# A change to a kernel

A Trainium2 kernel in raw Bass. Each change is traced through the code before it is run; then its result is given, and at the end why.

## The kernel

This version passes the check below. Lines that stand in the diff are not repeated here, as marked.

~~~python
from contextlib import ExitStack
import concourse.bass as bass
from concourse import mybir
F32 = mybir.dt.float32
F32R = mybir.dt.float32r
I32 = mybir.dt.int32
# ... lines 7 to 41 stand in the diff
    GROUPS = NF // FEATS
    RING = 6
    SPLIT = 3
    QUARTERS = 4
    SLOTS = P // QUARTERS
    ROWS_Q = P // QUARTERS
    NB = 2
    BATCH_G = ROWS_Q // NB
    WRAP = DELTAS
    WIDE = NF + WRAP
# ... lines 52 to 61 stand in the diff
        def pb(name, shape):
            return ctx.enter_context(nc.psum_tensor(name, shape, F32))
        def sem(name):
            return ctx.enter_context(nc.semaphore(name))
        w1_high = sb("w1_high", [P, CHUNKS, HID1], F32R)
        w1_low = sb("w1_low", [P, CHUNKS, HID1], F32R)
        w2_high = sb("w2_high", [P, C1, HID2], F32R)
        w2_low = sb("w2_low", [P, C1, HID2], F32R)
        b1_sb = sb("b1_sb", [P, C1])
        b2_rows = sb("b2_rows", [P, HID2])
        w3_rows = sb("w3_rows", [P, HID2])
        identity = sb("identity", [P, P])
        w_stage = sb("w_stage", [P, STAGES, HID1])
        idx = sb("idx", [P, TILES, NF], I32)
        gathered = sb("gathered", [P, RING, FEATS, D])
        emb = [sb(f"emb_{k}", [P, P, NF]) for k in range(2)]
# ... lines 78 to 85 stand in the diff
        hid1 = sb("hid1", [P, HID1])
        hid1_t = hid1[:].rearrange("p (c b) -> p c b", c=C1)
        hid1_high = sb("hid1_high", [P, C1, P], F32R)
# ... lines 89 to 130 stand in the diff
        bias2_done = sem("bias2_done")
        y_ready = sem("y_ready")
# ... lines 133 to 161 stand in the diff
            def load_weight(n):
                kind, c, rows = STAGED[n]
                wait(sp, w_low_done, n - STAGES + 1)
                slot = n % STAGES
                if kind == "w1" and c < NF:
                    src, dst = w_dense[c * P:(c + 1) * P, :], w_stage[:, slot, :]
                elif kind == "w1":
                    src = w_pairs[pair_base[c - NF]:pair_base[c - NF] + rows, :]
                    dst = w_stage[0:rows, slot, :]
                else:
# ... lines 172 to 223 stand in the diff
            pool.wait_ge(ids_loaded[0], 16)
            for t in range(TILES):
                if t == 1:
                    pool.wait_ge(ids_loaded[1], 16)
                for g in range(GROUPS):
                    slot = ring_slot(t, g)
                    wait(pool, group_transposed, t * GROUPS + g - RING + 1)
                    for k in range(FEATS):
                        f = g * FEATS + k
                        pool.indirect_dma_start(
# ... lines 234 to 244 stand in the diff
                kind, c, rows = STAGED[n]
                slot = n % STAGES
                act.wait_ge(w_loaded[slot], (n // STAGES + 1) * 16)
                if kind == "w1":
                    dst, src = w1_high[0:rows, c, :], w_stage[0:rows, slot, :]
                else:
                    dst = w2_high[:, c:c + 2, :].rearrange("p c n -> p (c n)")
                    src = w_stage[:, slot, :]
                nc.scalar.activation(dst, src, ACT.Copy).then_inc(w_high_done, 1)
# ... lines 254 to 267 stand in the diff
                        weight_high(n)
                act.wait_ge(group_transposed, t * GROUPS + g + 1)
                if t == LAST and g == GROUPS - 1:
                    copy_whole(t, g)
                    copy_high(t, g)
# ... lines 273 to 291 stand in the diff
                    nc.scalar.activation(hid1_t[:, c, :], p_hid1_t[:, c, :], ACT.Relu,
                                         bias=b1_sb[:, c:c + 1]).then_inc(hid1_relu_done, 1)
# ... lines 294 to 334 stand in the diff
            def weight_low(n):
                kind, c, rows = STAGED[n]
                slot = n % STAGES
                dve.wait_ge(w_high_done, n + 1)
                if kind == "w1":
                    dst, src = w1_low[0:rows, c, :], w_stage[0:rows, slot, :]
                    high = w1_high[:].bitcast(F32)[0:rows, c, :]
                else:
                    dst = w2_low[:, c:c + 2, :].rearrange("p c n -> p (c n)")
                    src = w_stage[:, slot, :]
                    high = w2_high[:].bitcast(F32)[:, c:c + 2, :].rearrange("p c n -> p (c n)")
                nc.vector.tensor_tensor(dst, src, high, ALU.subtract).then_inc(w_low_done, 1)
            def group_low(t, g):
                s = t * GROUPS + g
                if t == 0:
                    for n in range(FEATS * g, FEATS * (g + 1)):
# ... lines 351 to 369 stand in the diff
                nc.vector.tensor_copy(hid1[:], p_hid1[t % 2][:]).then_inc(hid1_copied, 1)
# ... lines 371 to 382 stand in the diff
                half = HID1 // 2
                for h in range(2):
                    nc.vector.tensor_copy(hid1[:, h * half:(h + 1) * half],
                                          p_hid1[t % 2][:, h * half:(h + 1) * half]).then_inc(hid1_copied, 1)
            def last_hid1_split(t):
                dve.wait_ge(hid2_done, t)
                for c in range(C1):
                    dve.wait_ge(hid1_relu_done, t * C1 + c + 1)
                    nc.vector.tensor_copy(hid1_high[:, c, :], hid1_t[:, c, :]).then_inc(hid1_high_done, 1)
                    dve.wait_ge(hid1_high_done, t + 1 + c)
                    nc.vector.tensor_tensor(hid1_low[:, c, :], hid1_t[:, c, :], hid1_high_f32[:, c, :],
                                            ALU.subtract).then_inc(hid1_low_done, 1)
            def layer3(t):
                dve.wait_ge(hid2_done, t + 1)
# ... lines 397 to 449 stand in the diff
            def three_passes(dst, high, low, w_high, w_low, start, stop):
                nc.tensor.matmul(dst, high, w_high, start=start, stop=False)
                nc.tensor.matmul(dst, high, w_low, start=False, stop=False)
                return nc.tensor.matmul(dst, low, w_high, start=False, stop=stop)
            def layer1_group(t, g, par, first=False):
                s = t * GROUPS + g
                if g == 0:
                    wait(pe, hid1_copied, t - 1)
                pe.wait_ge(group_low_done, s + 1)
                for k in range(FEATS):
                    f = g * FEATS + k
                    if first:
                        pe.wait_ge(w_low_done, f + 1)
                    last = three_passes(p_hid1[par][:], emb_high[:, g % SPLIT, k, :], emb_low[:, g % SPLIT, k, :],
# ... lines 464 to 476 stand in the diff
                wait(pe, hid1_relu_done, t * C1)
                for c in range(C1):
                    last = nc.tensor.transpose(p_hid1_t[:, c, :], hid1[:, c * P:(c + 1) * P], identity[:])
                last.then_inc(hid1_transposed, 1)
            def last_transpose_hid1(t):
                for half in range(2):
                    pe.wait_ge(hid1_copied, t + 1 + half)
                    for c in range(half * C1 // 2, (half + 1) * C1 // 2):
                        last = nc.tensor.transpose(last_hid1_t[half][:, c, :], hid1[:, c * P:(c + 1) * P],
                                                   identity[:])
                    last.then_inc(hid1_transposed, 1)
            def layer2(t, by_chunk=False):
                wait(pe, bias2_done, t)
                for c in range(C1):
                    if by_chunk or c == 0:
                        pe.wait_ge(hid1_low_done, t + 1 + c)
                    last = three_passes(p_hid2[:, 0:HID2], hid1_high[:, c, :], hid1_low[:, c, :],
                                        w2_high[:, c, :], w2_low[:, c, :], c == 0, c == C1 - 1)
                last.then_inc(hid2_done, 1)
            def pair_products(t, par, calls):
# ... lines 497 to 551 stand in the diff
                layer2(t, by_chunk=True)
            pe.wait_ge(identity_loaded, 16)
            pe.wait_ge(zeroed, 1)
# ... lines 555 to 561 stand in the diff
                    tile(2 * i + 2 + k, k)
            tile(LAST - 1, 0)
            last_tile(LAST, 1)
N_TABLES = 27
def kernel(**inputs):
    import numpy as np
    import concourse.bacc as bacc
    from concourse.bass_utils import run_bass_kernel_spmd
# ... lines 570 to 582 stand in the diff
        "w3": np.asarray(inputs["W_top3"]).reshape(-1),
        "eye": np.eye(P, dtype=np.float32),
    }
    for f in range(N_TABLES):
        arrays[f"tbl_{f}"] = np.asarray(inputs[f"tbl_{f}"])
    arrays = {k + "_dram": np.ascontiguousarray(v) for k, v in arrays.items()}
# ... lines 589 to 595 stand in the diff
~~~

## The check

Each version is built for the chip and then run in the instruction-level simulator with its race detector on. The run must end, and the outputs must be finite and agree with the reference within bounds. A version can fail by a data race, a semaphore race, a deadlock, NaN or inf, wrong values, a read of memory that it has not written, or a refusal by the build. The simulator fills memory that was never written with NaN and refuses most reads of bytes that still belong to an earlier tile.

## Change 1, to the kernel above

~~~diff
--- before.py
+++ after.py
@@ -7,35 +7,33 @@
 ACT = mybir.ActivationFunctionType
 ALU = mybir.AluOpType
 P = 128
-def pair_layout(features, ctx_rows):
+def pair_layout(features):
     deltas = (features - 1) // 2
     per_chunk = features // 3
     first_pair = features * P
     first_ctx = first_pair + features * (features - 1) // 2
-    room = P - per_chunk * deltas
-    ctx_in_chunk = [min(room, ctx_rows), ctx_rows - min(room, ctx_rows), 0]
-    rows, taken = [], 0
+    rows = []
     for c in range(3):
-        rows.append([first_ctx + taken + k for k in range(ctx_in_chunk[c])])
-        taken += ctx_in_chunk[c]
         for i in range(c * per_chunk, (c + 1) * per_chunk):
             for delta in range(1, deltas + 1):
                 a, b = sorted((i, (i + delta) % features))
-                rows[c].append(first_pair + a * features - a * (a + 1) // 2 + b - a - 1)
-    return rows, ctx_in_chunk
-def dlrm_tower(nc, ids, tables, ctx_t, w_dense, w_pairs, b1_t, w2, b2, w3, eye, out):
+                rows.append(first_pair + a * features - a * (a + 1) // 2 + b - a - 1)
+            rows.append(first_ctx + i)
+    return rows
+def dlrm_tower(nc, ids, tables, ctx_rows, w_dense, w_pairs, b1_t, w2, b2, w3, eye, out):
     B, NF = ids.shape
     D = tables[0].shape[1]
     HID1 = w_dense.shape[1]
     HID2 = w2.shape[1]
     TILES = B // P
-    CTX = ctx_t.shape[0]
+    CTX = ctx_rows.shape[1]
     assert D == P and B % P == 0 and TILES % 2 == 0 and TILES >= 6 and NF == 27
     assert HID1 == 512 and HID2 <= 512 and HID1 % P == 0
-    pair_rows, ctx_in_chunk = pair_layout(NF, CTX)
     DELTAS = (NF - 1) // 2
     ROWS_I = NF // 3
-    K_PAIR = [len(r) for r in pair_rows]
+    assert CTX == NF
+    ROW = DELTAS + 1
+    K_PAIR = ROWS_I * ROW
     CHUNKS = NF + 3
     C1 = HID1 // P
     FEATS = 3
@@ -52,10 +50,11 @@
     STAGES = 6
     CALLS = 8
     PER_CALL = ROWS_Q // CALLS
+    SEQUENCE = [0, 1, 2, 3, 4, 5, "pairs", 6, 7, 8]
+    STEPS = len(SEQUENCE)
     ids_t = ids.rearrange("(t p) f -> p t f", p=P)
+    ctx_t = ctx_rows.rearrange("(t p) n -> p t n", p=P)
     out_t = out.rearrange("(t p) o -> t p o", p=P)
-    pairs_d = nc.dram_tensor("pairs_dram", [QUARTERS, SLOTS, WIDE, ROWS_Q], F32, kind="Internal")
-    pairs_rows = pairs_d.ap().rearrange("s r c g -> (s r) c g")
     with ExitStack() as ctx:
         def sb(name, shape, dt=F32):
             return ctx.enter_context(nc.sbuf_tensor(name, shape, dt))
@@ -78,8 +77,9 @@
         emb_high = sb("emb_high", [P, SPLIT, FEATS, P], F32R)
         emb_low = sb("emb_low", [P, SPLIT, FEATS, P], F32R)
         emb_high_f32 = emb_high[:].bitcast(F32)
-        prod = sb("prod", [P, NF, ROWS_Q])
-        inter = sb("inter", [P, 3, P])
+        ctx_sb = sb("ctx_sb", [P, TILES, CTX])
+        products = sb("products", [P, WIDE, ROWS_Q])
+        pairs = sb("pairs", [P, NF, ROW])
         inter_high = sb("inter_high", [P, 3, P], F32R)
         inter_low = sb("inter_low", [P, 3, P], F32R)
         inter_high_f32 = inter_high[:].bitcast(F32)
@@ -89,42 +89,37 @@
         hid1_low = sb("hid1_low", [P, C1, P], F32R)
         hid1_high_f32 = hid1_high[:].bitcast(F32)
         hid2 = sb("hid2", [P, HID2])
-        y = sb("y", [P, 2, 1])
+        y = sb("y", [P, TILES, 1])
         p_hid1 = [pb(f"p_hid1_{k}", [P, HID1]) for k in range(2)]
         p_group = [pb(f"p_group_{k}", [P, 4, P]) for k in range(2)]
-        p_prod = [pb(f"p_prod_{k}", [P, 512]) for k in range(2)]
+        p_prod = pb("p_prod", [P, NB, 512])
         p_hid1_t = pb("p_hid1_t", [P, C1, P])
         p_hid2 = pb("p_hid2", [P, 512])
-        last_hid1_t = [p_hid1_t, p_group[0]]
+        last_hid1_t = [p_hid1_t, p_group[1]]
         identity_loaded = sem("identity_loaded")
         consts_loaded = sem("consts_loaded")
         w_loaded = [sem(f"w_loaded_{k}") for k in range(STAGES)]
         ids_loaded = [sem(f"ids_loaded_{k}") for k in range(2)]
         group_gathered = [sem(f"group_gathered_{k}") for k in range(RING)]
-        prod_stored = sem("prod_stored")
-        wrap_stored = sem("wrap_stored")
-        ctx_loaded = sem("ctx_loaded")
-        pairs_loaded = sem("pairs_loaded")
-        last_chunk_loaded = [sem(f"last_chunk_{c}_loaded") for c in range(3)]
-        last_quarter_loaded = sem("last_quarter_loaded")
         y_stored = sem("y_stored")
         group_transposed = sem("group_transposed")
         group_used = sem("group_used")
-        prod_bank_done = sem("prod_bank_done")
+        products_done = sem("products_done")
+        pairs_transposed = sem("pairs_transposed")
         hid1_done = sem("hid1_done")
         hid1_transposed = sem("hid1_transposed")
         hid2_done = sem("hid2_done")
         w_high_done = sem("w_high_done")
         group_high_done = sem("group_high_done")
         group_copied = sem("group_copied")
-        prod_copied_act = sem("prod_copied_act")
         inter_high_done = sem("inter_high_done")
         hid1_relu_done = sem("hid1_relu_done")
         hid1_high_done = sem("hid1_high_done")
         zeroed = sem("zeroed")
         w_low_done = sem("w_low_done")
         group_low_done = sem("group_low_done")
-        prod_copied_dve = sem("prod_copied_dve")
+        rows_done = sem("rows_done")
+        pairs_placed = sem("pairs_placed")
         inter_low_done = sem("inter_low_done")
         hid1_copied = sem("hid1_copied")
         hid1_low_done = sem("hid1_low_done")
@@ -133,29 +128,23 @@
         def wait(eng, s, value):
             if not isinstance(value, int) or value > 0:
                 eng.wait_ge(s, value)
-        W1_CHUNKS = [("w1", c, P if c < NF else K_PAIR[c - NF]) for c in range(CHUNKS)]
+        W1_CHUNKS = [("w1", c, P if c < NF else K_PAIR) for c in range(CHUNKS)]
         W2_PAIRS = [("w2", c, P) for c in range(0, C1, 2)]
         STAGED = W1_CHUNKS + W2_PAIRS
-        pair_base = [sum(K_PAIR[:c]) for c in range(3)]
-        CTX_DMAS = sum(1 for n in ctx_in_chunk if n)
-        PAIR_DMAS = 3 * QUARTERS
-        LAST_ORDER = (1, 0, 2)
+        pair_base = [c * K_PAIR for c in range(3)]
         LAST = TILES - 1
-        CONSTS = 3
+        CONSTS = 4
         def ring_slot(t, g):
             return (t * GROUPS + g) % RING
-        def bank_of(t, g):
-            return p_group[(t * GROUPS + g) % 2][:, 0:FEATS, :]
-        def product_copy(b):
-            src = p_prod[b][:, 0:BATCH_G * NF].rearrange("p (g c) -> p g c", c=NF)
-            return prod[:, :, b * BATCH_G:(b + 1) * BATCH_G].rearrange("p c g -> p g c"), src
-        def load_pairs(eng, c, loaded, quarters=range(QUARTERS)):
-            for s in quarters:
-                lo, i0 = ctx_in_chunk[c], c * ROWS_I
-                src = bass.AP(pairs_d, ((s * SLOTS + i0) * WIDE + i0 + 1) * ROWS_Q,
-                              [[(WIDE + 1) * ROWS_Q, ROWS_I], [ROWS_Q, DELTAS], [1, ROWS_Q]])
-                eng.dma_start(inter[lo:lo + ROWS_I * DELTAS, c, s * ROWS_Q:(s + 1) * ROWS_Q],
-                              src).then_inc(loaded, 16)
+        def bank_of(g):
+            return p_group[SEQUENCE.index(g) % 2][:, 0:FEATS, :]
+        pairs_bank = p_group[SEQUENCE.index("pairs") % 2][:, 0:3, :]
+        last_pairs_bank = [p_group[0][:, 0, :], p_prod[:, 0, 0:P], p_prod[:, 1, 0:P]]
+        def steps(first_tile=0):
+            return [(t, n) for t in range(first_tile, TILES) for n in SEQUENCE if t or n != "pairs"]
+        def chunk_columns(c):
+            return pairs[:, c * ROWS_I:(c + 1) * ROWS_I, :].rearrange("p i n -> p (i n)")
+        diagonals = bass.AP(products, ROWS_Q, [[WIDE * ROWS_Q, P], [ROWS_Q + 1, NF], [ROWS_Q, DELTAS]])
         block = ctx.enter_context(nc.Block())
         @block.sync
         def _(sp):
@@ -172,52 +161,22 @@
                     src = w2.rearrange("(c p) n -> p c n", p=P)[:, c:c + 2, :]
                     dst = w_stage[:, slot, :].rearrange("p (c n) -> p c n", c=2)
                 sp.dma_start(dst, src).then_inc(w_loaded[slot], 16)
-            def load_ctx(t):
-                wait(sp, inter_low_done, t)
-                k = 0
-                for c in range(3):
-                    n = ctx_in_chunk[c]
-                    if n:
-                        sp.dma_start(inter[0:n, c, :],
-                                     ctx_t[k:k + n, t * P:(t + 1) * P]).then_inc(ctx_loaded, 16)
-                        k += n
-            def store_products(t):
-                sp.wait_ge(prod_copied_act, t + 1)
-                sp.wait_ge(prod_copied_dve, t + 1)
-                wait(sp, pairs_loaded, t * (PAIR_DMAS * 16))
-                sp.dma_start(pairs_rows[:, 0:NF, :], prod[:]).then_inc(prod_stored, 16)
-                sp.dma_start(pairs_rows[:, NF:WIDE, :], prod[:, 0:WRAP, :]).then_inc(wrap_stored, 16)
             def store_y(t):
                 sp.wait_ge(y_ready, t + 1)
-                sp.dma_start(out_t[t], y[:, t % 2, :]).then_inc(y_stored, 16)
+                sp.dma_start(out_t[t], y[:, t, :]).then_inc(y_stored, 16)
             sp.dma_start(idx[:, 0:1, :], ids_t[:, 0:1, :]).then_inc(ids_loaded[0], 16)
             sp.dma_start(identity[:], eye).then_inc(identity_loaded, 16)
             for n in range(STAGES):
                 load_weight(n)
             sp.dma_start(idx[:, 1:TILES, :], ids_t[:, 1:TILES, :]).then_inc(ids_loaded[1], 16)
+            sp.dma_start(ctx_sb[:], ctx_t).then_inc(consts_loaded, 16)
             sp.dma_start(b1_sb[:], b1_t).then_inc(consts_loaded, 16)
             sp.dma_start(b2_rows[:], b2.partition_broadcast(P)).then_inc(consts_loaded, 16)
             sp.dma_start(w3_rows[:], w3.partition_broadcast(P)).then_inc(consts_loaded, 16)
             for n in range(STAGES, len(STAGED)):
                 load_weight(n)
-            sp.wait_ge(zeroed, 1)
-            for t in range(LAST):
-                load_ctx(t)
-                store_products(t)
-                sp.wait_ge(prod_stored, (t + 1) * 16)
-                sp.wait_ge(wrap_stored, (t + 1) * 16)
-                for c in range(3):
-                    load_pairs(sp, c, pairs_loaded)
-                if t > 0:
-                    store_y(t - 1)
-            load_ctx(LAST)
-            store_products(LAST)
-            sp.wait_ge(prod_stored, TILES * 16)
-            sp.wait_ge(wrap_stored, TILES * 16)
-            load_pairs(sp, 1, last_chunk_loaded[1])
-            load_pairs(sp, 2, last_chunk_loaded[2], range(QUARTERS - 1))
-            store_y(LAST - 1)
-            store_y(LAST)
+            for t in range(TILES):
+                store_y(t)
             sp.wait_ge(y_stored, TILES * 16)
         @block.gpsimd
         def _(pool):
@@ -234,11 +193,6 @@
                             gathered[:, slot, k, :], None, tables[f],
                             bass.IndirectOffsetOnAxis(ap=idx[:, t, f:f + 1], axis=0),
                         ).then_inc(group_gathered[slot], 16)
-            pool.wait_ge(inter_low_done, LAST)
-            pool.wait_ge(prod_stored, TILES * 16)
-            load_pairs(pool, 0, last_chunk_loaded[0])
-            pool.wait_ge(wrap_stored, TILES * 16)
-            load_pairs(pool, 2, last_quarter_loaded, [QUARTERS - 1])
         @block.scalar
         def _(act):
             def weight_high(n):
@@ -254,14 +208,14 @@
             def copy_high(t, g):
                 s = t * GROUPS + g
                 wait(act, group_used, s - SPLIT + 1)
-                nc.scalar.activation(emb_high[:, s % SPLIT, :, :], bank_of(t, g),
+                nc.scalar.activation(emb_high[:, s % SPLIT, :, :], bank_of(g),
                                      ACT.Copy).then_inc(group_high_done, 1)
             def copy_whole(t, g):
                 if g == 0:
-                    wait(act, prod_bank_done, (t - 1) * NB)
+                    wait(act, products_done, t - 1)
                 f0 = g * FEATS
                 nc.scalar.activation(emb[t % 2][:, :, f0:f0 + FEATS].rearrange("p b f -> p f b"),
-                                     bank_of(t, g), ACT.Copy).then_inc(group_copied, 1)
+                                     bank_of(g), ACT.Copy).then_inc(group_copied, 1)
             def group_copies(t, g):
                 if t == 0:
                     for n in range(FEATS * g, FEATS * (g + 1)):
@@ -273,19 +227,16 @@
                 else:
                     copy_high(t, g)
                     copy_whole(t, g)
-                if t == 0 and g == GROUPS - 1:
-                    for n in range(NF, len(STAGED)):
-                        weight_high(n)
-            def copy_products(t):
-                act.wait_ge(prod_bank_done, t * NB + 1)
-                wait(act, prod_stored, t * 16)
-                wait(act, wrap_stored, t * 16)
-                nc.scalar.activation(*product_copy(0), ACT.Copy).then_inc(prod_copied_act, 1)
-            def inter_to_high(t):
-                act.wait_ge(pairs_loaded, (t + 1) * (PAIR_DMAS * 16))
-                act.wait_ge(ctx_loaded, (t + 1) * (CTX_DMAS * 16))
+            def pairs_high(t):
+                act.wait_ge(pairs_transposed, t + 1)
                 wait(act, hid1_done, t)
-                nc.scalar.activation(inter_high[:], inter[:], ACT.Copy).then_inc(inter_high_done, 1)
+                nc.scalar.activation(inter_high[:], pairs_bank, ACT.Copy).then_inc(inter_high_done, 1)
+            def last_pairs_high(t):
+                act.wait_ge(hid1_done, t)
+                for c in range(3):
+                    act.wait_ge(pairs_transposed, t + 1 + c)
+                    nc.scalar.activation(inter_high[0:K_PAIR, c, :], last_pairs_bank[c][0:K_PAIR, :],
+                                         ACT.Copy).then_inc(inter_high_done, 1)
             def relu1(t):
                 act.wait_ge(hid1_transposed, t + 1)
                 for c in range(C1):
@@ -294,41 +245,30 @@
                 act.wait_ge(hid1_relu_done, (t + 1) * C1)
                 wait(act, hid2_done, t)
                 nc.scalar.activation(hid1_high[:], hid1_t, ACT.Copy).then_inc(hid1_high_done, 1)
-            def last_inter_to_high(t):
-                act.wait_ge(ctx_loaded, (t + 1) * (CTX_DMAS * 16))
-                act.wait_ge(hid1_done, t)
-                for c in LAST_ORDER:
-                    by_gpsimd = 1 if c == 2 else 0
-                    act.wait_ge(last_chunk_loaded[c], (QUARTERS - by_gpsimd) * 16)
-                    if by_gpsimd:
-                        act.wait_ge(last_quarter_loaded, 16)
-                    nc.scalar.activation(inter_high[:, c, :], inter[:, c, :], ACT.Copy).then_inc(inter_high_done, 1)
             def last_relu1(t):
                 for c in range(C1):
                     half = c // (C1 // 2)
                     act.wait_ge(hid1_transposed, t + 1 + half)
                     nc.scalar.activation(hid1_t[:, c, :], last_hid1_t[half][:, c, :], ACT.Relu,
                                          bias=b1_sb[:, c:c + 1]).then_inc(hid1_relu_done, 1)
-            act.wait_ge(zeroed, 1)
+            order = steps()
             group_copies(0, 0)
             group_copies(0, 1)
-            for t in range(TILES):
-                for g in range(GROUPS):
-                    ahead = t * GROUPS + g + 2
-                    if ahead < TILES * GROUPS:
-                        group_copies(ahead // GROUPS, ahead % GROUPS)
-                    if g == 0 and t == 0:
-                        act.wait_ge(consts_loaded, CONSTS * 16)
-                    if g == 0 and t >= 2:
-                        relu1(t - 2)
-                    if g == 1 and t >= 1:
-                        copy_products(t - 1)
-                    if g == GROUPS - 2 and 1 <= t < LAST:
-                        inter_to_high(t - 1)
-            inter_to_high(LAST - 1)
-            copy_products(LAST)
+            for k, (t, n) in enumerate(order):
+                if k + 2 < len(order):
+                    ahead_t, ahead = order[k + 2]
+                    if ahead == "pairs":
+                        pairs_high(ahead_t - 1)
+                    else:
+                        group_copies(ahead_t, ahead)
+                if n == 0 and t == 0:
+                    act.wait_ge(consts_loaded, CONSTS * 16)
+                if n == 0 and t >= 2:
+                    relu1(t - 2)
+                if t == 1 and n != "pairs" and NF + n < len(STAGED):
+                    weight_high(NF + n)
             relu1(LAST - 1)
-            last_inter_to_high(LAST)
+            last_pairs_high(LAST)
             last_relu1(LAST)
         @block.vector
         def _(dve):
@@ -351,19 +291,29 @@
                         weight_low(n)
                 dve.wait_ge(group_high_done, s + 1)
                 dve.wait_ge(group_copied, s + 1)
-                nc.vector.tensor_tensor(emb_low[:, s % SPLIT, :, :], bank_of(t, g),
+                nc.vector.tensor_tensor(emb_low[:, s % SPLIT, :, :], bank_of(g),
                                         emb_high_f32[:, s % SPLIT, :, :], ALU.subtract).then_inc(group_low_done, 1)
-                if t == 0 and g == GROUPS - 1:
-                    for n in range(NF, len(STAGED)):
-                        weight_low(n)
-            def copy_products(t):
-                dve.wait_ge(prod_bank_done, t * NB + 2)
-                wait(dve, prod_stored, t * 16)
-                wait(dve, wrap_stored, t * 16)
-                nc.vector.tensor_copy(*product_copy(1)).then_inc(prod_copied_dve, 1)
-            def inter_to_low(t):
+            def products_to_rows(t):
+                by_feature = p_prod[:, :, 0:BATCH_G * NF].rearrange("p b (g c) -> p c b g", c=NF)
+                rows = products[:].rearrange("p c (b g) -> p c b g", b=NB)
+                dve.wait_ge(products_done, t + 1)
+                wait(dve, pairs_placed, 2 * t)
+                nc.vector.transpose(rows[:, 0:NF], by_feature).then_inc(rows_done, 1)
+                nc.vector.transpose(rows[:, NF:WIDE], by_feature[:, 0:WRAP]).then_inc(rows_done, 1)
+                dve.wait_ge(rows_done, 2 * (t + 1))
+                wait(dve, pairs_transposed, t)
+                nc.vector.tensor_copy(pairs[:, :, 0:DELTAS], diagonals).then_inc(pairs_placed, 1)
+                nc.vector.tensor_copy(pairs[:, :, DELTAS], ctx_sb[:, t, :]).then_inc(pairs_placed, 1)
+            def pairs_low(t):
                 dve.wait_ge(inter_high_done, t + 1)
-                nc.vector.tensor_tensor(inter_low[:], inter[:], inter_high_f32, ALU.subtract).then_inc(inter_low_done, 1)
+                nc.vector.tensor_tensor(inter_low[:], pairs_bank, inter_high_f32,
+                                        ALU.subtract).then_inc(inter_low_done, 1)
+            def last_pairs_low(t):
+                for c in range(3):
+                    k = K_PAIR
+                    dve.wait_ge(inter_high_done, t + 1 + c)
+                    nc.vector.tensor_tensor(inter_low[0:k, c, :], last_pairs_bank[c][0:k, :],
+                                            inter_high_f32[0:k, c, :], ALU.subtract).then_inc(inter_low_done, 1)
             def copy_hid1(t):
                 dve.wait_ge(hid1_done, t + 1)
                 wait(dve, hid1_low_done, t)
@@ -371,12 +321,6 @@
             def hid1_to_low(t):
                 dve.wait_ge(hid1_high_done, t + 1)
                 nc.vector.tensor_tensor(hid1_low[:], hid1_t, hid1_high_f32, ALU.subtract).then_inc(hid1_low_done, 1)
-            def last_inter_to_low(t, arrivals):
-                for n in arrivals:
-                    c = LAST_ORDER[n]
-                    dve.wait_ge(inter_high_done, t + 1 + n)
-                    nc.vector.tensor_tensor(inter_low[:, c, :], inter[:, c, :], inter_high_f32[:, c, :],
-                                            ALU.subtract).then_inc(inter_low_done, 1)
             def last_copy_hid1(t):
                 dve.wait_ge(hid1_done, t + 1)
                 dve.wait_ge(hid1_low_done, t)
@@ -397,53 +341,68 @@
                 wait(dve, y_ready, t)
                 nc.vector.tensor_tensor(hid2[:], p_hid2[:, 0:HID2], b2_rows[:], ALU.add).then_inc(bias2_done, 1)
                 dve.wait_ge(bias2_done, t + 1)
-                wait(dve, y_stored, (t - 1) * 16)
                 nc.vector.scalar_tensor_tensor(out=hid2[:], in0=hid2[:], scalar=0.0, in1=w3_rows[:],
                                                op0=ALU.max, op1=ALU.mult,
-                                               accum_out=y[:, t % 2, :]).then_inc(y_ready, 1)
-            for bank in p_prod:
-                nc.vector.memset(bank[:], 0.0)
-            nc.vector.memset(inter[:], 0.0).then_inc(zeroed, 1)
-            dve.wait_ge(zeroed, 1)
+                                               accum_out=y[:, t, :]).then_inc(y_ready, 1)
+            nc.vector.memset(p_prod[:], 0.0).then_inc(zeroed, 1)
+            order = steps()
             group_low(0, 0)
             group_low(0, 1)
-            for t in range(TILES):
-                for g in range(GROUPS):
-                    ahead = t * GROUPS + g + 2
-                    if ahead < TILES * GROUPS:
-                        group_low(ahead // GROUPS, ahead % GROUPS)
-                    if g == 0 and t == 0:
-                        dve.wait_ge(consts_loaded, CONSTS * 16)
-                    if g == 1 and t >= 2:
-                        hid1_to_low(t - 2)
-                    if g == 2 and t >= 1:
-                        copy_products(t - 1)
-                    if g == 4 and t >= 2:
-                        layer3(t - 2)
-                    if g == GROUPS - 2 and 1 <= t < LAST:
-                        inter_to_low(t - 1)
-                        copy_hid1(t - 1)
-            inter_to_low(LAST - 1)
-            copy_products(LAST)
+            for k, (t, n) in enumerate(order):
+                if k + 2 < len(order):
+                    ahead_t, ahead = order[k + 2]
+                    if ahead == "pairs":
+                        pairs_low(ahead_t - 1)
+                    else:
+                        group_low(ahead_t, ahead)
+                if n == 0 and t == 0:
+                    dve.wait_ge(consts_loaded, CONSTS * 16)
+                if t == 1 and n != "pairs" and NF + n < len(STAGED):
+                    weight_low(NF + n)
+                if n == 1 and t >= 2:
+                    hid1_to_low(t - 2)
+                if n == 2 and t >= 1:
+                    products_to_rows(t - 1)
+                if n == 4 and t >= 2:
+                    layer3(t - 2)
+                if n == 6 and 1 <= t < LAST:
+                    copy_hid1(t - 1)
+            products_to_rows(LAST)
             copy_hid1(LAST - 1)
             hid1_to_low(LAST - 1)
-            last_inter_to_low(LAST, [0])
+            last_pairs_low(LAST)
             layer3(LAST - 1)
-            last_inter_to_low(LAST, [1, 2])
             last_copy_hid1(LAST)
             last_hid1_split(LAST)
             layer3(LAST)
         @block.tensor
         def _(pe):
             def transpose_group(t, g, par):
-                s = t * GROUPS + g
+                at = SEQUENCE.index(g)
                 slot = ring_slot(par, g)
                 pe.wait_ge(group_gathered[slot], (landings(t, g, par)) * (FEATS * 16))
-                wait(pe, group_low_done, s - 1)
+                if at >= 2 and SEQUENCE[at - 2] == "pairs" and not (isinstance(t, int) and t == 0):
+                    pe.wait_ge(inter_low_done, t)
+                elif at < 2:
+                    wait(pe, group_low_done, t * GROUPS + g - 1)
+                else:
+                    before = [n for n in SEQUENCE[:at - 1] if n != "pairs"][-1]
+                    pe.wait_ge(group_low_done, t * GROUPS + before + 1)
                 for k in range(FEATS):
-                    last = nc.tensor.transpose(p_group[(par * GROUPS + g) % 2][:, k, :], gathered[:, slot, k, :],
-                                               identity[:])
+                    last = nc.tensor.transpose(bank_of(g)[:, k, :], gathered[:, slot, k, :], identity[:])
                 last.then_inc(group_transposed, 1)
+            def transpose_pairs(t):
+                before = SEQUENCE[SEQUENCE.index("pairs") - 2]
+                pe.wait_ge(pairs_placed, 2 * (t + 1))
+                pe.wait_ge(group_low_done, (t + 1) * GROUPS + before + 1)
+                for c in range(3):
+                    last = nc.tensor.transpose(pairs_bank[0:K_PAIR, c, :], chunk_columns(c), identity[:])
+                last.then_inc(pairs_transposed, 1)
+            def last_transpose_pairs(t):
+                pe.wait_ge(pairs_placed, 2 * (t + 1))
+                for c in range(3):
+                    nc.tensor.transpose(last_pairs_bank[c][0:K_PAIR, :], chunk_columns(c),
+                                        identity[:]).then_inc(pairs_transposed, 1)
             def landings(t, g, par):
                 first = (par * GROUPS + g) // RING + 1
                 return first + (t - par) * GROUPS // RING if isinstance(t, int) else first + (t - par) // 2 * 3
@@ -464,13 +423,13 @@
                                         w1_high[:, f, :], w1_low[:, f, :], f == 0, False)
                 last.then_inc(group_used, 1)
             def layer1_pairs(t, par, by_chunk=False):
-                for n, c in enumerate(LAST_ORDER if by_chunk else range(3)):
-                    if by_chunk or n == 0:
-                        pe.wait_ge(inter_low_done, t + 1 + n)
-                    k = K_PAIR[c]
+                for c in range(3):
+                    if by_chunk or c == 0:
+                        pe.wait_ge(inter_low_done, t + 1 + c)
+                    k = K_PAIR
                     last = three_passes(p_hid1[par][:], inter_high[0:k, c, :], inter_low[0:k, c, :],
                                         w1_high[0:k, NF + c, :], w1_low[0:k, NF + c, :], False,
-                                        n == 2)
+                                        c == 2)
                 last.then_inc(hid1_done, 1)
             def transpose_hid1(t):
                 pe.wait_ge(hid1_copied, t + 1)
@@ -497,55 +456,64 @@
                 for n in calls:
                     if n == 0:
                         pe.wait_ge(group_copied, (t + 1) * GROUPS)
-                        wait(pe, prod_copied_act, t)
-                    if n == CALLS // NB:
-                        wait(pe, prod_copied_dve, t)
+                        wait(pe, rows_done, 2 * t)
                     b, k0 = n // (CALLS // NB), n % (CALLS // NB) * PER_CALL
                     for k in range(k0, k0 + PER_CALL):
                         for s in range(QUARTERS):
                             x = emb[par][:, s * ROWS_Q + b * BATCH_G + k, :]
-                            last = nc.tensor.matmul(p_prod[b][s * SLOTS:s * SLOTS + NF, k * NF:(k + 1) * NF],
+                            last = nc.tensor.matmul(p_prod[s * SLOTS:s * SLOTS + NF, b, k * NF:(k + 1) * NF],
                                                     x, x, start=True, stop=True)
-                    if n % (CALLS // NB) == CALLS // NB - 1:
-                        last.then_inc(prod_bank_done, 1)
+                    if n == CALLS - 1:
+                        last.then_inc(products_done, 1)
             def tile(t, par, depth=2):
                 other = (par + 1) % 2
-                for g in range(GROUPS):
-                    if g < GROUPS - 2:
-                        transpose_group(t, g + 2, par)
+                order = [n for n in SEQUENCE if depth or n != "pairs"]
+                for at, n in enumerate(order):
+                    if at + 2 >= len(order):
+                        transpose_group(t + 1, at + 2 - len(order), other)
+                    elif order[at + 2] == "pairs":
+                        transpose_pairs(t - 1)
                     else:
-                        transpose_group(t + 1, g + 2 - GROUPS, other)
-                    layer1_group(t, g, par, depth == 0)
-                    if g == 0 and depth >= 1:
+                        transpose_group(t, order[at + 2], par)
+                    if n == "pairs":
+                        if depth == 1:
+                            pe.wait_ge(w_low_done, len(STAGED))
+                        layer1_pairs(t - 1, other)
+                    else:
+                        layer1_group(t, n, par, depth == 0)
+                    if n == 0 and depth >= 1:
                         pair_products(t - 1, other, [3, 4, 5])
-                    if g == 1 and depth >= 1:
+                    if n == 1 and depth >= 1:
                         pair_products(t - 1, other, [6, 7])
-                    if g == 2 and depth >= 2:
+                    if n == 2 and depth >= 2:
                         layer2(t - 2)
-                    if g == GROUPS - 2 and depth >= 1:
-                        layer1_pairs(t - 1, other)
-                    if g == GROUPS - 1:
+                    if n == GROUPS - 1:
                         pair_products(t, par, [0, 1, 2])
                         if depth >= 1:
                             transpose_hid1(t - 1)
             def last_tile(t, par):
                 other = (par + 1) % 2
-                for g in range(GROUPS - 1):
-                    if g < GROUPS - 3:
-                        transpose_group(t, g + 2, par)
-                    layer1_group(t, g, par)
-                    if g == 0:
+                for at, n in enumerate(SEQUENCE[:-1]):
+                    ahead = SEQUENCE[at + 2] if at + 2 < STEPS - 1 else None
+                    if ahead == "pairs":
+                        transpose_pairs(t - 1)
+                    elif ahead is not None:
+                        transpose_group(t, ahead, par)
+                    if n == "pairs":
+                        layer1_pairs(t - 1, other)
+                    else:
+                        layer1_group(t, n, par)
+                    if n == 0:
                         pair_products(t - 1, other, [3, 4, 5])
-                    if g == 1:
+                    if n == 1:
                         pair_products(t - 1, other, [6, 7])
-                    if g == 2:
+                    if n == 2:
                         layer2(t - 2)
-                    if g == GROUPS - 3:
-                        transpose_group(t, GROUPS - 1, par)
+                transpose_group(t, GROUPS - 1, par)
                 pair_products(t, par, range(CALLS))
-                layer1_pairs(t - 1, other)
                 layer1_group(t, GROUPS - 1, par)
                 transpose_hid1(t - 1)
+                last_transpose_pairs(t)
                 layer2(t - 1)
                 layer1_pairs(t, par, by_chunk=True)
                 last_transpose_hid1(t)
@@ -555,7 +523,6 @@
             transpose_group(0, 0, 0)
             transpose_group(0, 1, 0)
             tile(0, 0, depth=0)
-            pe.wait_ge(w_low_done, len(STAGED))
             tile(1, 1, depth=1)
             with pe.Fori(0, TILES // 2 - 2) as i:
                 for k in range(2):
@@ -570,13 +537,14 @@
     nc = bacc.Bacc("TRN2", target_bir_lowering=False, num_devices=1)
     w1 = np.asarray(inputs["W_top1"])
     dense_ctx = np.asarray(inputs["dense_ctx"])
-    pair_rows, _ = pair_layout(N_TABLES, dense_ctx.shape[1])
-    pair_rows = np.array([r for chunk in pair_rows for r in chunk])
+    pair_rows = pair_layout(N_TABLES)
+    padding = N_TABLES - dense_ctx.shape[1]
+    w_padded = np.concatenate([w1, np.zeros((padding, w1.shape[1]), w1.dtype)])
     arrays = {
         "ids": np.asarray(inputs["ids"]),
-        "ctx_t": np.ascontiguousarray(dense_ctx.T),
+        "ctx_rows": np.pad(dense_ctx, ((0, 0), (0, padding))),
         "w_dense": np.ascontiguousarray(w1[:N_TABLES * P]),
-        "w_pairs": np.ascontiguousarray(w1[pair_rows]),
+        "w_pairs": np.ascontiguousarray(w_padded[np.array(pair_rows)]),
         "b1_t": np.ascontiguousarray(np.asarray(inputs["b_top1"]).reshape(-1, P).T),
         "w2": np.asarray(inputs["W_top2"]),
         "b2": np.asarray(inputs["b_top2"]),
@@ -589,7 +557,7 @@
     aps = {k[:-5]: nc.dram_tensor(k, v.shape, mybir.dt.from_np(v.dtype), kind="ExternalInput").ap()
            for k, v in arrays.items()}
     out = nc.dram_tensor("out_dram", (dense_ctx.shape[0], 1), F32, kind="ExternalOutput").ap()
-    dlrm_tower(nc, aps["ids"], [aps[f"tbl_{f}"] for f in range(N_TABLES)], aps["ctx_t"], aps["w_dense"],
+    dlrm_tower(nc, aps["ids"], [aps[f"tbl_{f}"] for f in range(N_TABLES)], aps["ctx_rows"], aps["w_dense"],
                aps["w_pairs"], aps["b1_t"], aps["w2"], aps["b2"], aps["w3"], aps["eye"], out)
     r = run_bass_kernel_spmd(nc, [arrays], core_ids=[0])
     return r.results[0]["out_dram"]
~~~

### Trace

1. Hunks in order.
 - Layout: `pair_layout` returns one flat list, each feature giving 13 pair rows plus one context row. `ROW = 14`, `K_PAIR = 126`.
 - `SEQUENCE` inserts "pairs" between groups 5 and 6. The DRAM scratch goes.
 - Buffers: `prod` and `inter` go; `ctx_sb`, `products`, `pairs` come. `y` has one slot per tile, `p_prod` becomes one two-bank tensor, and `last_hid1_t[1]` moves to `p_group[1]`.
 - Semaphores: `products_done`, `pairs_transposed`, `rows_done`, `pairs_placed` replace the DMA ones. `CONSTS` becomes 4.
 - SP and Pool lose the pair traffic.
 - ACT gets `pairs_high` and `last_pairs_high`; weights 27 to 31 move into tile 1.
 - DVE gets `products_to_rows`, `pairs_low`, `last_pairs_low`.
 - PE gets `transpose_pairs`, new bank waits, and an earlier `layer1_pairs`.
 - Host: context padded to 27 columns, weights padded and permuted.

2. Space. HID2 is 256, from the w2 staging view of a 512-wide slot. Per-partition bytes: w1 122880, w2 8192, b1/b2/w3/identity 2576, w_stage 12288, gathered 9216, emb 27648, emb high/low 9216, products 5120, pairs 1512, inter high/low 3072, hid1 trio 6144, hid2 1024. The sum is 208888. idx, ctx_sb and y add 220 * TILES. The Trainium skill's SBUF page gives about 208 KiB usable, so 16 tiles fit with 212408. B is not printed, so this stays a residual risk. PSUM: 2+2+2+1+1 = 8 banks, exactly full.

3. Do the products reach the right places? PE writes the product of features j and c for batch row 32s+16b+k at partition 32s+j, bank b, column 27k+c. `by_feature` has shape [128,27,2,16], so each fixed c gives 32 elements indexed by batch within the quarter. The 32x32 block transpose gives `products[32s+16b+k, c, j]`. That is one batch row per partition, in natural order. The destination view has the same shape, and 27*32 and 13*32 are whole blocks.

4. Are partitions 27 to 31 of each quarter written? `nc.vector.memset(p_prod[:], 0.0)` covers both banks, and PE has `pe.wait_ge(zeroed, 1)` before any product. The matmuls with M=27 leave those rows' data alone. No NaN enters. The source is one PSUM operand in fp32 and the destination is SBUF, both reachable by VectorE. The Trainium skill does not say whether the transpose takes three free dimensions.

5. `diagonals`: offset 32 + 33i + 32d means c = 1+i+d, j = i. First element: c=1, j=0. Last, i=26 and d=12: c=39, j=26, offset 1274 of 1280. Columns 27 to 39 come from `rows[:, NF:WIDE]`, features 0 to 12. Thus the pair is (i, (i+delta)%27) with delta 1 to 13, as the host rows say. `pairs[:, :, DELTAS]` takes context i against weight row `first_ctx + i`. Chunk c is 9*14 = 126 columns and `pair_base` is 126c. Padded context is zero against zero weights.

6. Ordering in `products_to_rows`. DVE waits `products_done` t+1, and `pairs_placed` 2t guards overwriting `products`. `rows_done` 2(t+1) orders the same-engine read after write. `pairs_transposed` t guards overwriting `pairs`. PE's next writing of p_prod waits `rows_done` 2t at call 0. Both counted semaphores are raised only by DVE and waited on at full totals.

7. Banks: 0,1,0,1,0,1,pairs 0,6 in 1,7 in 0,8 in 1.
 - Tile 0 has no pairs, so 5 and 6 are adjacent in bank 1. Does 6 wait for 5? at=7, `before` = 5, wait is 6: group 5 is finished.
 - Group 7 in tile 0 falls to the last branch, `before` = 5, wait 6, covering group 4, the prior bank 0 user. Group 8: `before` = 6, wait 7.
 - Tile 1 group 0 waits 8 (group 7), group 1 waits 9 (group 8).
 - Middle tile t: pairs waits 9t+5, so group 4 is done; group 7 waits `inter_low_done` t, the pairs reader of this tile; group 8 waits for 6.
 Each low pass follows both ACT copies, so the DVE count covers ACT's reads as well.

8. `pairs_high` reads 128 partitions though 126 are transposed. Rows 126 and 127 hold group 4's full transpose, finite and ordered; `inter_high[0:k]` excludes them. The transpose input [128,126] with a 128-square identity yields [126,128], matching the destination.

9. Deadlock in tile 1. PE at n=1 ends calls 6 and 7. DVE at n=2 runs `group_low(1,4)` (PE transposed it at n=2), weight 29, then `products_to_rows(0)`, giving `pairs_placed` 2. PE at n=4 waits 2 and low count 14, both reached. ACT `pairs_high(0)` and then DVE `pairs_low(0)` come before weight 31 on each queue, and neither needs weight 31. PE then waits `w_low_done` 32 at the pairs step; 27+0 to 27+4 complete it. SP's last load waits only 26. `layer2` first reads w2 in tile 2.

10. Middle tile: `pairs_high(t-1)` waits `hid1_done` t-1, met in the previous tile. `copy_hid1(t-1)` at n=6 follows PE's pairs step, and `transpose_hid1` at n=8 waits for it. `copy_whole(t,0)` waits `products_done` t-1, so tile t-2, the same emb half, has been read. `p_hid1[par]` is still guarded by `hid1_copied` t-1.

11. Last tile. SEQUENCE[:-1] transposes 2 to 5, pairs, 6, 7, then 8 after the loop. DVE blocks on `group_low(LAST,8)` only until that transpose, and nothing PE needs lies behind it. `products_to_rows(LAST)` waits for all eight calls, whose rows wait was met at n=2. Then `copy_hid1` releases `transpose_hid1`, and ACT's `relu1` releases `hid1_to_low`.

12. `last_transpose_pairs` has no explicit bank wait. Who still reads those banks? p_group[0] last held group 7; PE already passed `group_low_done` for group 8. p_prod's readers ended before `pairs_placed` 2(LAST+1), since the copies come after the `rows_done` wait. Each chunk has its own bank, so ACT, DVE and PE work on separate banks. `inter_high_done` is LAST + 1 + c on both sides. `p_group[1]` is free after group 8.

13. Consts: four DMAs, full wait of 64 before any use. `y` slots are never reused, so dropping the `y_stored` wait is sound; SP waits for each `y_ready`. ACT's dropped `zeroed` wait guarded the removed `inter` and the old p_prod copies; ACT's p_prod reads now come behind PE, which waits `zeroed`.

14. Weighing. No ordering, index or count fault emerges. The riskiest new access is the unguarded-looking write to p_prod in `last_transpose_pairs`, closed by `pe.wait_ge(pairs_placed, 2 * (t + 1))`. What remains is build acceptance: the strided DVE transpose from PSUM, and the SBUF total for an unseen B. The forecast is a pass, with a build refusal as the main alternative.

Verdict before the run: it passes the check (chance of passing: 84 in 100).

### Result

The version passed the check. It also gave the right result on a Trainium2 chip.

## Why change 1 passed

A near version failed with a semaphore race:

~~~text
SemaphoreRace: DVE (I-2680) waits for semaphore $116 y_stored >= 16, which can be met by SP (I-118) (incremented it to 16) and also by SP (I-120) (incremented it to 32): on hardware the wait may pass after either.
~~~

From that version to this one (the hunks that bear on the fault; 5 others are left out):

~~~diff
--- before.py
+++ after.py
@@ -236,5 +236,5 @@
                 for c in range(3):
                     act.wait_ge(pairs_transposed, t + 1 + c)
-                    nc.scalar.activation(inter_high[0:K_PAIR, c, :], last_pairs_bank[0:K_PAIR, c, :],
+                    nc.scalar.activation(inter_high[0:K_PAIR, c, :], last_pairs_bank[c][0:K_PAIR, :],
                                          ACT.Copy).then_inc(inter_high_done, 1)
             def relu1(t):
@@ -342,8 +342,7 @@
                 nc.vector.tensor_tensor(hid2[:], p_hid2[:, 0:HID2], b2_rows[:], ALU.add).then_inc(bias2_done, 1)
                 dve.wait_ge(bias2_done, t + 1)
-                wait(dve, y_stored, (t - 1) * 16)
                 nc.vector.scalar_tensor_tensor(out=hid2[:], in0=hid2[:], scalar=0.0, in1=w3_rows[:],
                                                op0=ALU.max, op1=ALU.mult,
-                                               accum_out=y[:, t % 2, :]).then_inc(y_ready, 1)
+                                               accum_out=y[:, t, :]).then_inc(y_ready, 1)
             nc.vector.memset(p_prod[:], 0.0).then_inc(zeroed, 1)
             order = steps()
~~~

The easiest place to break is the output store. SP now runs `for t in range(TILES): store_y(t)`, where each store waits only for `y_ready`, so two stores can be in flight on `y_stored`. The near version still had `wait(dve, y_stored, (t - 1) * 16)` and the two slots `y[:, t % 2, :]`. Its message says that DVE's wait for 16 can be met by SP I-118 or by I-120. The DMA page of the Trainium skill gives the rule: with two DMAs in flight on one semaphore, the later one's early engine completions can fill the count before the earlier has landed.

This version gives `y` TILES slots and drops the DVE wait. No slot is reused, so nothing needs a partial count. The only wait left is `sp.wait_ge(y_stored, TILES * 16)`, a total that is reached only when every store has landed.

The kernel before the change had the same DVE wait and passed. There SP waited for `prod_stored` and `wrap_stored` of later DMAs between most stores. That likely ordered the earlier store ahead of the next, by the skill's strongly ordered increment. The last two stores had no such wait between them, but none was needed: SP issues the last store only after DVE's last wait on `y_stored` has passed. This protection is inferred and not run. `last_pairs_bank` also differs between the two versions, but the message does not concern it.

The trace in hindsight. Step 13 decided it: "`y` slots are never reused", with SP's final full wait as the only wait on `y_stored` left. It closed the memory reuse but never asked whether a partial `y_stored` count could be met by two stores, which is what the near version failed on. Step 2 recounts to 208888 bytes plus 220 per tile but rests on an unprinted B. The pass settles that doubt for the tested size, and the run on the chip settles step 4's open question on the strided PSUM transpose form used here.

To carry over. When a change removes the waits that stood between DMAs sharing one semaphore, check every remaining wait on a partial count of it. Giving each transfer its own buffer slot and waiting only for the full total removes the need for such a wait.
